# A change to a kernel

A Trainium2 kernel in raw Bass. Each change is traced through the code before it is run; then its result is given, and at the end why.

## The inputs

From the reference program:

~~~python
kernel_name = 'mk_perceiver_d2_seqx_r4_6d7c9e'
~~~

The reference program's inputs, by name, type and shape:

~~~text
x: float32 [1, 128, 256]
ctx_1024: float32 [1, 12544, 256]
mask_BxSxS2_ff1: float32 [1, 128, 12544]
L0_xattn_Wq: float32 [256, 256]
L0_xattn_bq: float32 [256]
L0_xattn_Wk: float32 [256, 256]
L0_xattn_bk: float32 [256]
L0_xattn_Wv: float32 [256, 256]
L0_xattn_bv: float32 [256]
L0_attn_ln1_w: float32 [256]
L0_attn_ln1_b: float32 [256]
L0_attn_q_w: float32 [64, 256]
L0_attn_q_b: float32 [64]
L0_attn_k_w: float32 [64, 256]
L0_attn_k_b: float32 [64]
L0_attn_v_w: float32 [256, 256]
L0_attn_v_b: float32 [256]
L0_attn_o_w: float32 [256, 256]
L0_attn_o_b: float32 [256]
L0_attn_ln2_w: float32 [256]
L0_attn_ln2_b: float32 [256]
L0_attn_f1_w: float32 [1024, 256]
L0_attn_f1_b: float32 [1024]
L0_attn_f2_w: float32 [256, 1024]
L0_attn_f2_b: float32 [256]
L0_ffn_w_gate: float32 [1024, 256]
L0_ffn_w_up: float32 [1024, 256]
L0_ffn_w_down: float32 [256, 1024]
L1_xattn_Wq: float32 [256, 256]
L1_xattn_bq: float32 [256]
L1_xattn_Wk: float32 [256, 256]
L1_xattn_bk: float32 [256]
L1_xattn_Wv: float32 [256, 256]
L1_xattn_bv: float32 [256]
L1_xattn_Wo: float32 [256, 256]
L1_xattn_bo: float32 [256]
L1_attn_time_decay: float32 [256]
L1_attn_time_first: float32 [256]
L1_attn_time_mix: float32 [256]
L1_attn_combined_mix: float32 [256]
L1_attn_Wk: float32 [256, 256]
L1_attn_Wv: float32 [256, 256]
L1_attn_Wr: float32 [256, 256]
L1_attn_Wo: float32 [256, 256]
L1_ffn_w1: float32 [1024, 256]
L1_ffn_conv_w: float32 [1024, 1, 3]
L1_ffn_conv_b: float32 [1024]
L1_ffn_w2: float32 [256, 1024]
~~~

## The kernel

This version passes the check below. Parts that the changes do not touch are left out, as marked.

~~~python
from contextlib import ExitStack
import concourse.bass as bass
from concourse import mybir
ALU = mybir.AluOpType
ACT = mybir.ActivationFunctionType
F32 = mybir.dt.float32
BF16 = mybir.dt.bfloat16
AX_X = mybir.AxisListType.X
P = 128
D = 256
DC = D // P
H = 16
# ... lines 13 to 16 left out
NB = SK // KB
HALF = KB // 2
VW = 32
FF = 1024
FC = FF // P
FEAT = 64
QKV = 2 * FEAT + D
ROUND = 12582912.0
MASK_SCALE = 1e-4
LN_EPS = 1e-5
# ... lines 27 to 31 left out
def perceiver(nc, a, out):
    with ExitStack() as ctx:
        def sb(name, shape, dt=F32):
            return ctx.enter_context(nc.sbuf_tensor(name, shape, dt))
        signals = {}
        def sig(name):
            if name not in signals:
                signals[name] = ctx.enter_context(nc.semaphore(name))
            return signals[name]
        ps_scores = ctx.enter_context(nc.psum_tensor("ps_scores", [P, 4, 512], F32))
        ps_max = ctx.enter_context(nc.psum_tensor("ps_max", [P, 2, 512], F32))
        ps_proj = ctx.enter_context(nc.psum_tensor("ps_proj", [P, 512], F32))
# ... lines 44 to 51 left out
        probs = sb("probs", [P, 4, 8 * P])
# ... lines 53 to 67 left out
        ones = sb("ones", [P, P])
# ... lines 69 to 75 left out
        bv = [sb(f"bv{l}", [P, D]) for l in range(2)]
        bo = sb("bo", [P, D])
        tern = [sb(f"tern{n}", [P, 2 * FF], BF16) for n in range(5)]
        small = sb("small", [P, 96])
        stat = sb("stat", [P, 64])
        xs = [sb(f"x{n}", [P, D]) for n in range(2)]
        xn = sb("xn", [P, D])
# ... lines 83 to 86 left out
        def cut(r, sizes):
            at, got = 0, []
# ... lines 89 to 93 left out
        def three(x, n=DC):
            return x.rearrange("p (c t) -> p c t", c=n)
        w_qkv, w_o, w_f1, w_f2, b_qkv, b_o, b_f2 = cut(room_w, [DC * QKV, DC * D, DC * FF, FC * D, QKV, D, D])
        w_qkv, w_o, w_f1, w_f2 = three(w_qkv), three(w_o), three(w_f1), three(w_f2, FC)
        w_kvro = cut(room_w, [4 * DC * D])[0].rearrange("p (w c n) -> p w c n", w=4, c=DC)
        qf, qz = cut(room_t, [D, 2 * D])
        a0, a1, z, feat, feat_e, feat_t, att, vone, tmp = cut(room_t, [D, D, QKV, P, P, DC * P, P, D + 2, D])
        gelu, big, bigq, bigt = cut(masks, [FF, FF, FF // 2, FF // 2])
        rt, xm, kk, uk, pmax, ev, aa, bb, num, den = cut(
            room_t, [DC * (P + 2), DC * P, DC * P, DC * P, DC * (P + 1), DC * P, DC * (P + 1), DC * (P + 1), DC * P, DC * P])
        dd, ee = cut(masks, [4 * DC * P, 4 * DC * P])
        hp, hc, hs = [three(x, FC) for x in cut(masks, [FC * (P + 2), FC * P, FC * P])]
        hq, hqt = [x.bitcast(BF16) for x in cut(room_t, [FF // 2, FF // 2])]
        b_f1, conv_w, conv_b = small[:, 0:8], small[:, 8:32].rearrange("p (c w) -> p c w", c=FC), small[:, 32:40]
# ... lines 108 to 114 stand in the diff
            at = 2 * FF * n if n < 3 else 4 * DC * D + 2 * FF * (n - 3)
            return room_w[:, at:at + 2 * FF]
        PIECE = 512
        PIECES = 2 * FF // PIECE
# ... lines 119 to 165 left out
        def sums_turned_in(m, t):
            return in_stage(m, t) == SUMS_AT and stage(m, t) > STAGES_OF[m // NB][0]
        def late_bank(m, t):
# ... lines 169 to 175 stand in the diff
            first, middle = SCORED_AT[l][t], WEIGHED_AT[l][t]
            if m == NB:
# ... lines 178 to 190 left out
        for l in range(2):
# ... lines 192 to 194 left out
            for m in range(NB * l, NB * (l + 1)):
                for t in range(TILES):
                    counts = count_at(m, t)
                    MAXIMA[m, t] = []
                    for k in range(3):
                        here = []
                        for to, count in zip((m, m + 1, m + 2), counts):
                            at = done.get(to, 0)
# ... lines 203 to 211 stand in the diff
                                read[turn_of] = 2 * H * to + j + 1
                                turn_of = 1 - turn_of
                        MAXIMA[m, t].append(here)
# ... lines 215 to 217 left out
        LENT_VALUES_AT = {5: 2}
        def tiles_of(u):
# ... lines 220 to 225 stand in the diff
            if m == 0:
                return (ps_max[:, j % 2, :], ps_scores[:, j % 2, :])[1 - j // 2 % 2]
# ... lines 228 to 251 left out
        def _(sp):
# ... lines 253 to 255 left out
            def row(dst, name, n, said):
                sp.dma_start(dst, a[name].rearrange("(o n) -> o n", o=1).to_broadcast([P, n])).then_inc(sig(said), 16)
            def col(dst, name):
                sp.dma_start(dst, a[name]).then_inc(sig("consts"), 16)
# ... lines 260 to 266 left out
            def load_mask_t(m):
                need("scores_biased", TILES * (m - 1))
                need("bias_added", 2 * TILES * (m - 1))
                sp.dma_start(three(mask_t[m % 2], TILES), a["mask_t"][:, m]).then_inc(sig(f"mask_t_loaded{m % 2}"), 16)
# ... lines 271 to 278 left out
            sp.dma_start(xs[0][:, :], a["x"]).then_inc(sig("x_loaded"), 16)
# ... lines 280 to 334 left out
        def _(pool):
# ... lines 336 to 355 left out
            def bias(m, part):
# ... lines 357 to 360 left out
            def ternary(i):
                n, step, piece = i // (3 * PIECES), i // PIECES % 3, i % PIECES
                cols = slice(PIECE * piece, PIECE * (piece + 1))
# ... lines 364 to 368 left out
                if step == 0:
                    ins = nc.gpsimd.tensor_scalar(w, w, w_scale[:, n:n + 1], -1.0, ALU.mult, ALU.max)
                elif step == 1:
                    ins = nc.gpsimd.tensor_scalar(w, w, 1.0, ROUND, ALU.min, ALU.add)
                else:
                    ins = nc.gpsimd.tensor_scalar(tern[n][:, cols], w, ROUND, None, ALU.subtract)
# ... lines 375 to 388 left out
            def max_change(m):
                pool.wait_ge(sig("max_chain"), 2 * m + 2)
                need("decay_ready", m - 1)
                nc.gpsimd.tensor_tensor(by_head(max_step[m % 2]), run_max(m - 1), run_max(m), ALU.subtract).then_inc(sig("max_changes"), 1)
            def decay_sums(m):
                pool.wait_ge(sig("decay_ready"), m + 1)
                need("acc_added", m)
                nc.gpsimd.tensor_tensor(acc[:, :, :], acc[:, :, :], decay[m % 2][:, :].unsqueeze(2).to_broadcast([P, H, HD + 1]),
                                        ALU.mult).then_inc(sig("acc_decayed"), 1)
            for half in range(2):
                cols = slice(HALF * half, HALF * (half + 1))
                pool.wait_ge(sig("k_copied"), half + 1)
                nc.gpsimd.tensor_copy(k_high[0][:, 0, cols], k_full[0][:, 0, cols]).then_inc(sig("first_high"), 1)
# ... lines 402 to 436 left out
            for c in range(DC):
                nc.gpsimd.tensor_scalar(three(uk)[:, c, :], three(kk)[:, c, :], first_t[:, c:c + 1], None, ALU.add).then_inc(sig("first_added"), 1)
            pool.wait_ge(sig("exps"), 2)
            pool.wait_ge(sig("aa_ready"), DC)
            nc.gpsimd.tensor_tensor(three(uk), three(aa)[:, :, 0:P], ee[:, 0:D].rearrange("p (c t) -> p c t", c=DC), ALU.mult).then_inc(sig("numerator"), 1)
# ... lines 442 to 447 stand in the diff
            done = FC - len(CONV_SPLIT)
            for k in (0, 2):
                for c in range(len(CONV_SPLIT), FC):
                    tap = nc.gpsimd.tensor_scalar(xn[:, 0:P], hp[:, c, k:P + k], conv_w[:, c, k:k + 1], None, ALU.mult)
                    tap.then_inc(sig("pool_conv"), 1)
                    pool.wait_ge(sig("pool_conv"), done + 1)
                    nc.gpsimd.tensor_tensor(hc[:, c, :], hc[:, c, :], xn[:, 0:P], ALU.add).then_inc(sig("pool_conv"), 1)
# ... lines 455 to 457 left out
        def _(act):
            def need(name, value):
# ... lines 460 to 466 stand in the diff
                nc.scalar.activation(stat[:, 30:31], ones[:, 0:1], ACT.Sqrt).then_inc(sig("table_loaded"), 1)
            def turned(k, src, dst):
                act.wait_ge(sig("turned"), k + 1)
                nc.scalar.copy(dst, src).then_inc(sig("turned_copied"), 1)
            def abs_sum(n):
                act.wait_ge(sig(f"tern_loaded{n}"), 16)
                act.wait_ge(sig("abs_sums"), n)
                nc.scalar.activation(tern[n][:, :], w_stage(n), ACT.Abs, accum_out=w_sum[:, n:n + 1]).then_inc(sig("abs_sums"), 1)
            def keys_out(m, j, bank=ps_proj):
# ... lines 476 to 480 left out
                cols = slice(HALF * half, HALF * (half + 1))
                nc.scalar.activation(k_full[m % 3][:, oc, cols], bank[:, 0:HALF], ACT.Identity,
                                     bias=bk[m // NB][:, oc:oc + 1]).then_inc(sig("k_copied"), 1)
            def values_out(m, u, bank=ps_proj):
                act.wait_ge(sig("v_ready"), PAIRS * m + u + 1)
                at = tiles_of(u)
                need("pv_done", TILES * (m - 2) + at.stop)
                nc.scalar.copy(values[m % 2][:, at, :, 0:HD],
                               bank[:, 0:D * (at.stop - at.start)].rearrange("p (t h d) -> p t h d", h=H, d=HD)).then_inc(sig("v_copied"), 1)
# ... lines 490 to 504 left out
            def copy_second(T):
                act.wait_ge(sig("scores_ready"), 2 * T + 2)
                need("pv_done", T - 1)
                for k in range(2):
                    nc.scalar.copy(prob(T, 1)[:, 512 * k:512 * (k + 1)], ps_scores[:, 2 + k, :]).then_inc(sig("scores_copied"), 1)
# ... lines 510 to 518 left out
                nc.scalar.activation(prob(T, half), scores_half(T, half), ACT.Exp).then_inc(sig(f"exp_done{half}"), 1)
            def stage_sums(m, t):
# ... lines 521 to 527 stand in the diff
                if rowed(m, t):
                    rows_out(rowed(m, t), ps_scores[:, 0, :])
# ... lines 530 to 534 left out
            def between_out(*units):
                for u in units:
                    what, m, j = BETWEEN[u]
                    (keys_out if what == "k" else values_out)(m, j, between_bank(u))
            for l in range(2):
# ... lines 540 to 546 left out
                nc.scalar.activation(q_high[:, :, :, :].rearrange("p c z q -> p (c z q)"), ps_max[:, 1, :], ACT.Identity,
                                     scale=1.0 if l else MASK_SCALE).then_inc(sig("q_copied"), 1)
# ... lines 549 to 567 left out
                for n in range(NB):
                    m = NB * l + n
                    for t in range(TILES):
                        T = TILES * m + t
                        if l == 0 and is_last(m):
                            if t == 0:
                                stage_sums(m, t)
# ... lines 575 to 577 left out
                            projected(m, t)
                        elif l == 0:
# ... lines 580 to 585 stand in the diff
                            exp_in_place(T, 1)
                        else:
# ... lines 588 to 591 left out
                        if rowed(m, t):
                            max_out(rowed(m, t))
# ... lines 594 to 603 stand in the diff
                    between_out(4)
                    act.wait_ge(sig("feat_turned"), 1)
                    nc.scalar.copy(feat_t[0:FEAT, :], ps_max[0:FEAT, 0, 0:D]).then_inc(sig("feat_t_ready"), 1)
                    turned(2, ps_max[:, 0, 0:D], xn_t[:, :, :].rearrange("p c t -> p (c t)"))
                    between_out(5)
                    ln_root(3)
# ... lines 610 to 612 left out
                    for c in range(FC):
                        act.wait_ge(sig("f1_ready"), 4 * (c // 4) + 4)
                        nc.scalar.activation(three(gelu, FC)[:, c, :], ps_scores[:, c // 4, 128 * (c % 4):128 * (c % 4) + 128],
                                             ACT.Gelu, bias=b_f1[:, c:c + 1]).then_inc(sig("gelu_ready"), 1)
                    act.wait_ge(sig("table_loaded"), 1)
                    root_table()
                    ln_root(4)
                    act.wait_ge(sig("table_loaded"), 2)
                    nc.scalar.activation(stat[:, 30:31], ones[:, 0:1], ACT.Silu).then_inc(sig("table_loaded"), 1)
                    between_out(8, 9)
                    act.wait_ge(sig("xq_turned"), 1)
# ... lines 624 to 629 stand in the diff
                    for half in range(2):
                        act.wait_ge(sig("hq_turned"), half + 1)
                        nc.scalar.copy(bigt.bitcast(BF16)[:, 512 * half:512 * (half + 1)], hidden_bank(half)).then_inc(sig("hq_ready"), 1)
            turned(5, ps_max[:, 0, 0:D], xn_t[:, :, :].rearrange("p c t -> p (c t)"))
            ln_root(6)
            act.wait_ge(sig("turned"), 7)
            nc.scalar.copy(three(rt)[:, :, 1:P + 1], ps_max[:, 1, 0:D].rearrange("p (c t) -> p c t", c=DC)).then_inc(sig("turned_copied"), 1)
            act.wait_ge(sig("turned_copied"), 7)
            nc.scalar.activation(three(xm)[:, 1, :], three(rt)[:, 1, 1:P + 1], ACT.Identity, scale=t_mix[:, 1:2]).then_inc(sig("xm_begun"), 1)
# ... lines 639 to 641 left out
            nc.scalar.activation(num, ps_scores[:, 2, 0:D], ACT.Exp, scale=-1.0).then_inc(sig("r_exp"), 1)
# ... lines 643 to 647 left out
            nc.scalar.activation(stat[:, 30:31], ones[:, 0:1], ACT.Silu).then_inc(sig("table_loaded"), 1)
            act.wait_ge(sig("gq_turned"), 1)
            nc.scalar.copy(xn_t[:, :, :].rearrange("p c t -> p (c t)").bitcast(BF16)[:, 0:D], ps_max[:, 0, :].bitcast(BF16)[:, 0:D]).then_inc(sig("gq_ready"), 1)
            for c in CONV_SPLIT:
                act.wait_ge(sig("hidden_ready"), c // 4 + 1)
                nc.scalar.activation(hc[:, c, :], hp[:, c, 1:P + 1], ACT.Identity, scale=conv_w[:, c, 1:2],
                                     bias=conv_b[:, c:c + 1]).then_inc(sig("conv_first"), 1)
# ... lines 655 to 664 left out
        def _(dve):
            links = [0]
            def link(ins):
                links[0] += 1
                ins.then_inc(sig("dve_link"), 1)
                dve.wait_ge(sig("dve_link"), links[0])
            def note(ins):
                links[0] += 1
                ins.then_inc(sig("dve_link"), 1)
            def out_(ins, name, value=1):
                ins.then_inc(sig(name), 1)
                dve.wait_ge(sig(name), value)
# ... lines 677 to 680 left out
            def ln(k, src, dst, then):
                link(v.bn_stats(stat[:, 0:6], src))
                v.bn_aggr(stat[:, 6:8], stat[:, 0:6]).then_inc(sig("ln_var"), 1)
                dve.wait_ge(sig("ln_std"), k + 1)
                link(v.reciprocal(stat[:, 10:11], stat[:, 9:10]))
                ins = v.tensor_scalar(dst, src, stat[:, 6:7], stat[:, 10:11], ALU.subtract, ALU.mult)
                if then:
# ... lines 688 to 705 stand in the diff
                    note(v.tensor_reduce(stat[:, 12 + 16 * half:13 + 16 * half], src(half), AX_X, ALU.max, apply_absolute_value=True))
                dve.wait_ge(sig("dve_link"), links[0])
                link(v.tensor_scalar(stat[:, 13:14], stat[:, 12:13], stat[:, 28:29], 1e-5, ALU.max, ALU.max))
                link(v.reciprocal(stat[:, 14:15], stat[:, 13:14]))
                link(v.tensor_scalar(stat[:, 15:16], stat[:, 14:15], 127.0, None, ALU.mult))
                for half in range(2):
                    cols = slice(512 * half, 512 * (half + 1))
                    rounded(src(half), tmp_big(FF)[:, cols], dst[:, cols]).then_inc(sig(name), 1)
                note(v.tensor_scalar(stat[:, at:at + 1], stat[:, 13:14], 1.0 / 127.0, w_inv[:, w:w + 1], ALU.mult, ALU.mult))
                dve.wait_ge(sig("dve_link"), links[0])
            def tmp_big(width):
                return probs[:, 0, 0:width]
            def maximum(m, j):
# ... lines 719 to 723 left out
                if m < NB:
# ... lines 725 to 727 left out
                    ins = v.tensor_tensor_reduce(unread[:, j % 2, :], max_bank(m, j)[:, 0:HALF], mask_n[m % 2][:, HALF * half:HALF * (half + 1)],
                                                 1.0, -3e38, ALU.add, ALU.max, tile_max[:, h, half:half + 1])
                else:
                    ins = v.tensor_reduce(tile_max[:, h, half:half + 1], max_bank(m, j)[:, 0:HALF], AX_X, ALU.max)
                ins.then_inc(sig("max_free"), 1)
            def pair_maximum(m, i):
# ... lines 734 to 737 left out
                v.tensor_reduce(tile_max[:, :, half].rearrange("p (c g z) -> p c g z", c=DC, z=2)[:, c, g:g + 2, zz],
                                pair_bank(i)[:, :, 0:HALF], AX_X, ALU.max).then_inc(sig("max_free"), 2)
            def chain(m):
# ... lines 741 to 743 left out
                ins = v.tensor_reduce(block_max[:, :], tile_max[:, :, 0:1] if first else tile_max[:, :, :], AX_X, ALU.max)
                if m < NB:
                    link(ins)
                    ins = v.tensor_scalar(block_max[:, :], block_max[:, :], 1 / MASK_SCALE, -1 / MASK_SCALE, ALU.mult, ALU.add)
                ins.then_inc(c, 1)
# ... lines 749 to 752 left out
                need("max_changes", m)
                v.tensor_tensor(run_max(m), by_head(block_max), run_max(m - 1), ALU.max).then_inc(c, 1)
# ... lines 755 to 761 stand in the diff
                for n in (3, 4):
                    dve.wait_ge(sig(f"tern_loaded{n}"), 16)
                    v.tensor_reduce(w_sum[:, n:n + 1], w_stage(n), AX_X, ALU.add, apply_absolute_value=True).then_inc(sig("late_sums"), 1)
            def late_ternary(n):
                w = w_stage(n)
                link(v.tensor_scalar(w, w, w_scale[:, n:n + 1], -1.0, ALU.mult, ALU.max))
                link(v.tensor_scalar(w, w, 1.0, ROUND, ALU.min, ALU.add))
                v.tensor_scalar(tern[n][:, :], w, ROUND, None, ALU.subtract).then_inc(sig("late_ternary"), 1)
# ... lines 770 to 784 left out
            def bias_last(m, t):
# ... lines 786 to 788 left out
                for half in (1, 0):
                    dve.wait_ge(sig("scores_ready"), 2 * T + 1 + half)
                    v.tensor_tensor(prob(T, half).rearrange("p (h q) -> p h q", h=8),
                                    scores_in(T, half).rearrange("p a (h q) -> p (a h) q", q=P),
                                    three(mask_t[m % 2], TILES)[:, t, :].unsqueeze(1).to_broadcast([P, 8, P]),
                                    ALU.add).then_inc(sig("last_biased"), 1)
# ... lines 795 to 800 stand in the diff
                x_in = xs[l]
                ln(5 * l, x_in[:, :], xn[:, :], ("xn_ready", l + 1))
# ... lines 803 to 807 left out
                for zz in range(2):
                    v.tensor_scalar(qz5[:, zz, :, zz, :], qf.rearrange("p (e z d) -> p e z d", z=2, d=HD)[:, :, zz, :],
                                    HD ** -0.5, None, ALU.mult).then_inc(sig("qz_ready"), 1)
# ... lines 811 to 820 left out
                for n in range(NB):
                    m = NB * l + n
                    for t in range(TILES):
# ... lines 824 to 828 left out
                            bias_last(m, t)
                        elif l == 0:
# ... lines 831 to 840 stand in the diff
                            weight_scales(ps_proj[:, 0:2], slice(3, 5), "late_w_sums")
                            late_ternary(3)
                            late_ternary(4)
                        for k, j in behind_weighing:
# ... lines 845 to 850 stand in the diff
                            maximum(k, j)
                        if chained_late(m, t):
                            chain(chained(m, t))
                add_sums(STAGES_OF[l][1] - 1)
                dve.wait_ge(sig("acc_added"), STAGES_OF[l][1])
                link(v.reciprocal(rden[:, :], acc[:, :, HD]))
# ... lines 857 to 869 stand in the diff
                    out_(v.tensor_scalar(feat_e, z[:, 0:P], 0.0, None, ALU.min), "feat_min")
                    v.memset(vone[:, D:D + 1], 1.0)
                    v.tensor_copy(vone[:, 0:D], z[:, 2 * FEAT:QKV]).then_inc(sig("v_one"), 1)
                    dve.wait_ge(sig("feat_exp"), 1)
                    out_(v.scalar_tensor_tensor(out=feat, in0=z[:, 0:P], scalar=0.0, in1=feat_e, op0=ALU.max, op1=ALU.add), "feat_ready")
# ... lines 875 to 884 left out
                    ln(3, a1, xn[:, :], None)
                    dve.wait_ge(sig("ln2_loaded"), 32)
                    link(v.tensor_tensor(xn[:, :], xn[:, :], lnw[:, 0, :], ALU.mult))
                    out_(v.tensor_tensor(xn[:, :], xn[:, :], lnw[:, 1, :], ALU.add), "ln2_applied")
                    link(v.tensor_tensor(tmp, a1, b_f2, ALU.add))
# ... lines 890 to 897 stand in the diff
                        dve.wait_ge(sig("silu_ready"), 1 + half)
                        link(v.scalar_tensor_tensor(out=big[:, cols], in0=ps_scores[:, 2 + half, :], scalar=stat[:, 21:22],
                                                    in1=gelu[:, cols], op0=ALU.mult, op1=ALU.mult))
                    quant_halves(lambda half: big[:, 512 * half:512 * (half + 1)], bigq.bitcast(BF16), 2, 22, gated, "hq_made")
                    dve.wait_ge(sig("down_ready"), 1)
                    out_(v.scalar_tensor_tensor(out=xs[1][:, :], in0=ps_proj[:, 0:D], scalar=stat[:, 22:23], in1=x2,
                                                op0=ALU.mult, op1=ALU.add), "mid_free")
            out_(v.tensor_tensor(xn[:, :], probs[:, 1, 0:D], bv[1][:, :], ALU.add), "ov_ready")
            x4, x5, x6 = xs[0][:, :], xs[1][:, :], xs[0][:, :]
# ... lines 907 to 910 left out
            v.memset(three(aa)[:, :, 0:1], 0.0).then_inc(sig("mix_made"), 1)
            v.memset(three(bb)[:, :, 0:1], 0.0)
            v.tensor_scalar(one_mix, t_mix, -1.0, 1.0, ALU.mult, ALU.add)
            v.tensor_scalar(decay_t, t_decay, 1.0 / P, None, ALU.mult).then_inc(sig("mix_made"), 1)
            v.tensor_scalar(first_t, t_first, 1.0 / P, None, ALU.mult).then_inc(sig("mix_made"), 1)
# ... lines 916 to 920 left out
            for c in range(DC):
# ... lines 922 to 927 left out
                ins = v.scalar_tensor_tensor(out=xm3[:, c, :], in0=(before, after)[c], scalar=c_mix[:, c:c + 1], in1=xm3[:, c, :],
                                             op0=ALU.mult, op1=ALU.add)
                ins.then_inc(sig("xm_ready"), 1)
# ... lines 931 to 941 left out
            v.tensor_tensor(d4[:, 3], kk3, pm3[:, :, 1:P + 1], ALU.subtract).then_inc(sig("exponents"), 1)
# ... lines 943 to 945 left out
            v.tensor_tensor(d4[:, 1], uk3, three(den), ALU.subtract).then_inc(sig("exponents"), 1)
# ... lines 947 to 951 left out
            for c in range(DC):
                v.tensor_tensor_scan(three(aa)[:, c, 1:P + 1], e4[:, 2, c], three(ev)[:, c, :], 0.0, ALU.mult, ALU.add).then_inc(sig("aa_ready"), 1)
            for c in range(DC):
                note(v.tensor_tensor_scan(three(bb)[:, c, 1:P + 1], e4[:, 2, c], e4[:, 3, c], 0.0, ALU.mult, ALU.add))
            dve.wait_ge(sig("dve_link"), links[0])
            dve.wait_ge(sig("exps"), 2)
            dve.wait_ge(sig("aa_ready"), DC)
            v.tensor_tensor(three(ev), vps, e4[:, 1], ALU.mult).then_inc(sig("ev_ready"), 1)
# ... lines 960 to 974 stand in the diff
                dve.wait_ge(sig("w1_ready"), half + 1)
                v.tensor_tensor(hp[:, 4 * half:4 * half + 4, 1:P + 1], ps_scores[:, half, :].rearrange("p (c t) -> p c t", t=P),
                                step_row.unsqueeze(1).to_broadcast([P, 4, P]), ALU.mult).then_inc(sig("hidden_ready"), 1)
            dve.wait_ge(sig("hidden_ready"), 2)
            for chunks in (CONV_SPLIT[0:FC // 2], CONV_SPLIT[FC // 2:]):
                for c in chunks:
                    dve.wait_ge(sig("conv_first"), c + 1)
                    v.scalar_tensor_tensor(out=hc[:, c, :], in0=hp[:, c, 0:P], scalar=conv_w[:, c, 0:1], in1=hc[:, c, :],
                                           op0=ALU.mult, op1=ALU.add).then_inc(sig("conv_mid"), 1)
                for c in chunks:
                    dve.wait_ge(sig("conv_mid"), c + 1)
                    v.scalar_tensor_tensor(out=hc[:, c, :], in0=hp[:, c, 2:P + 2], scalar=conv_w[:, c, 2:3], in1=hc[:, c, :],
                                           op0=ALU.mult, op1=ALU.add).then_inc(sig("conv_done"), 1)
# ... lines 988 to 991 left out
            v.scalar_tensor_tensor(out=x6, in0=ps_proj[:, 0:D], scalar=stat[:, 26:27], in1=x5,
                                   op0=ALU.mult, op1=ALU.add).then_inc(sig("result"), 1)
        @block.tensor
        def _(pe):
            mm, tr = nc.tensor.matmul, nc.tensor.transpose
# ... lines 997 to 1003 left out
            def project(dst, w, src=xn_t):
                for c in range(DC):
                    last = mm(dst, src[:, c, :], w[:, c, :], start=(c == 0), stop=(c == DC - 1))
                return last
            def values_in(m, u, bank=ps_proj):
                l, at = m // NB, tiles_of(u)
# ... lines 1010 to 1054 left out
            def scores(m, t):
# ... lines 1056 to 1059 left out
                    pe.wait_ge(sig("k_copied"), 4 * m + 4)
                if t - 1 in LENT_VALUES_AT and values_in_block(m + 1):
# ... lines 1062 to 1067 stand in the diff
                    pe.wait_ge(sig("last_biased"), 2 * t - 1)
                    if t == 1:
# ... lines 1070 to 1118 left out
            def proj_free(then):
                if read_by[0]:
                    pe.wait_ge(sig(read_by[0][0]), read_by[0][1])
                read_by[0] = then
            def lent(m, t):
                if m == NB - 1:
                    pe.wait_ge(sig("last_biased"), 2 * t)
                else:
                    pe.wait_ge(sig("scores_biased" if m < NB else "exp_done0"), TILES * m + t + 1)
                return ps_scores[:, 0, :]
# ... lines 1129 to 1164 left out
            for l in range(2):
                pe.wait_ge(sig("xn_ready"), l + 1)
                turn(xn, ps_max[:, 0, :]).then_inc(sig("turned"), 1)
# ... lines 1168 to 1171 left out
                project(ps_proj[:, 0:D], wq[l]).then_inc(sig("q_ready"), 1)
# ... lines 1173 to 1211 left out
                for n in range(NB):
                    m = NB * l + n
                    for t in range(TILES):
                        scores(m, t)
# ... lines 1216 to 1225 stand in the diff
                        if t > 0:
                            weigh(m, t - 1)
                        elif n > 0:
                            weigh(m - 1, TILES - 1)
                        for k, j in behind_weighing:
# ... lines 1231 to 1236 stand in the diff
                            mm(ps_proj[:, 0:2], ones[:, :], w_sum[:, 3:5], start=True, stop=True).then_inc(sig("late_w_sums"), 1)
                        projections(m, t)
# ... lines 1239 to 1254 left out
                if l == 0:
                    pe.wait_ge(sig("mid_weights"), 16 * 9)
                    pe.wait_ge(sig("ln1_applied"), 1)
                    turn(xn, ps_max[:, 0, :]).then_inc(sig("turned"), 1)
                    pe.wait_ge(sig("turned_copied"), 2)
                    project(ps_proj[:, 0:QKV], w_qkv).then_inc(sig("qkv_ready"), 1)
# ... lines 1261 to 1266 left out
                    mm(ps_proj[:, 0:P], feat_t[0:FEAT, P:2 * P], feat_t[0:FEAT, 0:P], start=True, stop=True).then_inc(sig("att_ready"), 1)
                    pe.wait_ge(sig("att_masked"), 1)
                    pe.wait_ge(sig("v_one"), 1)
                    mm(ps_proj[:, 0:D + 1], att, vone[:, 0:D + 1], start=True, stop=True).then_inc(sig("num_ready"), 1)
# ... lines 1271 to 1274 left out
                    project(ps_proj[:, 0:D], w_o).then_inc(sig("o_ready"), 1)
                    between_in(6, 7)
                    pe.wait_ge(sig("ln2_applied"), 1)
                    turn(xn, ps_max[:, 0, :]).then_inc(sig("turned"), 1)
# ... lines 1279 to 1289 left out
                    pe.wait_ge(sig("xq_made"), 1)
# ... lines 1291 to 1305 left out
                    for half in range(2):
                        pe.wait_ge(sig("hq_made"), half + 1)
                        for c in range(4):
                            at = 512 * half + P * c
# ... lines 1310 to 1319 left out
            turn(xn, ps_max[:, 0, :]).then_inc(sig("turned"), 1)
            pe.wait_ge(sig("turned_copied"), 6)
            project(ps_proj[:, 0:D], wo).then_inc(sig("wo_ready"), 1)
            idle_products(3)
            pe.wait_ge(sig("rn_ready"), 1)
            turn(xn, ps_max[:, 1, :]).then_inc(sig("turned"), 1)
# ... lines 1326 to 1328 left out
            for n in (0, 2, 1):
                for o in range(DC):
                    for c in range(DC):
                        last = mm(ps_scores[:, n, P * o:P * (o + 1)], w_kvro[:, n, c, P * o:P * (o + 1)],
# ... lines 1333 to 1345 stand in the diff
            gqt = xn_t[:, :, :].rearrange("p c t -> p (c t)").bitcast(BF16)
            for c in range(FC):
                for k in range(DC):
                    last = mm(ps_scores[:, c // 4, P * (c % 4):P * (c % 4 + 1)], tern[3][:, FF * k + P * c:FF * k + P * (c + 1)],
# ... lines 1350 to 1369 left out
def laid_out(inputs):
    import numpy as np
    def cols(w):
# ... lines 1373 to 1419 left out
~~~

## The check

Each version is built for the chip and then run in the instruction-level simulator with its race detector on. The run must end, and the outputs must be finite and agree with the reference within bounds. A version can fail by a data race, a semaphore race, a deadlock, NaN or inf, wrong values, a read of memory that it has not written, or a refusal by the build. The simulator fills memory that was never written with NaN and refuses most reads of bytes that still belong to an earlier tile. The race detector takes semaphore waits and drains, with what follows from them, as order. Queue order serves between TensorE's matmuls and transposes, except in the row-tile case below; on another engine it does not order a compute instruction's write after an earlier compute instruction's read, whatever the distance. It also counts as data races, when nothing orders them, two engines on one PSUM bank and 32-partition quadrant, reads included; two matmuls from different row tiles of one tiling mode into one bank and quadrant; and two Pool instructions in which different Q7 cores both read or both write the same 16 partitions, the cores being counted from each operand's start partition. A wait on an engine's compute instruction covers its earlier compute instructions. Most reads of SBUF or PSUM bytes last written under another tensor's name are refused, padding included.

## Change 1, to the kernel above

~~~diff
--- before.py
+++ after.py
@@ -108,7 +108,7 @@
         t_decay, t_first, t_mix, c_mix = (small[:, 40 + 2 * n:42 + 2 * n] for n in range(4))
         one_mix, decay_t, first_t = (small[:, 48 + 2 * n:50 + 2 * n] for n in range(3))
         w_sum, w_mean, w_scale = small[:, 56:61], small[:, 61:66], small[:, 66:71]
-        w_inv, ln_eps = small[:, 71:76], small[:, 77:78]
+        w_inv, ln_eps, ln_eps2 = small[:, 71:76], small[:, 77:78], small[:, 78:79]
         step_row = probs[:, 2, 0:P]
         W_NAMES = ["L0_ffn_w_gate", "L0_ffn_w_up", "L0_ffn_w_down", "L1_ffn_w1", "L1_ffn_w2"]
         def w_stage(n):
@@ -169,7 +169,7 @@
             return m < NB and (t >= LAST_AT or m > 0 and t == SUMS_AT)
         def before_mask(m, t, count):
             return 0 if late_bank(m, t) else count if m == 0 or m >= NB else min(count, 1)
-        LAST_AT, SUMS_AT = 5, 1
+        LAST_AT, SUMS_AT, WEIGHTS_AT = 5, 1, 2
         def count_at(m, t):
             l, n = divmod(m, NB)
             own, now, ahead = (0, 0, 0), (0, 0, 0), (0, 0, 0)
@@ -203,9 +203,10 @@
                             here += [(to, j) for j in range(at, at + count[k])]
                             if count[k]:
                                 done[to] = at + count[k]
-                        two = m > 0 and k == 0 and len(here) == 2
+                        swapped = k == 0 and len(here) == 2 and (m == 0 or m >= NB and sum(count[1] for count in counts) == 2)
+                        two = m > 0 and k == 0 and len(here) == 2 and not swapped
                         for i, (to, j) in enumerate(here):
-                            if i == 0 and (two or k == 0 and late_bank(m, t) or len(here) == 3):
+                            if i == 0 and (two or k == 0 and late_bank(m, t) or len(here) == 3) or i == 1 and swapped:
                                 MAX_BANK[to, j] = 2
                             else:
                                 MAX_BANK[to, j], MAX_AFTER[to, j] = turn_of, read[turn_of]
@@ -220,6 +221,7 @@
             return (slice(0, 2), slice(2, 4), slice(4, 5), slice(5, 7))[u]
         CHAIN_AT, ROWS_AT = 5, 6
         LATE_AT = 4
+        BIAS_AT = 3
         def first_bank(u):
             return (ps_scores[:, 2, :], ps_scores[:, 3, :], ps_out)[u % 3]
         def max_bank(m, j):
@@ -442,6 +444,9 @@
             pool.wait_ge(sig("numerator"), 1)
             pool.wait_ge(sig("ev_ready"), 1)
             nc.gpsimd.tensor_tensor(uk, uk, ev, ALU.add).then_inc(sig("numerator"), 1)
+            pool.wait_ge(sig("numerator"), 2)
+            pool.wait_ge(sig("den_inverse"), 1)
+            nc.gpsimd.tensor_tensor(three(num)[:, 0, :], three(uk)[:, 0, :], three(den)[:, 0, :], ALU.mult).then_inc(sig("wkv_first"), 1)
             pool.wait_ge(sig("hidden_ready"), 2)
             for c in range(len(CONV_SPLIT), FC):
                 nc.gpsimd.tensor_scalar(hc[:, c, :], hp[:, c, 1:P + 1], conv_w[:, c, 1:2], conv_b[:, c:c + 1], ALU.mult, ALU.add).then_inc(sig("pool_conv"), 1)
@@ -460,7 +465,11 @@
                 if value > 0:
                     act.wait_ge(sig(name), value)
             def ln_root(k):
+                act.wait_ge(sig("ln_var"), k + 1 - int(k > 1))
+                nc.scalar.activation(stat[:, 9:10], stat[:, 7:8], ACT.Sqrt, bias=ln_eps).then_inc(sig("ln_std"), 1)
+            def ln_root_twice(k):
                 act.wait_ge(sig("ln_var"), k + 1)
+                nc.scalar.activation(stat[:, 31:32], stat[:, 7:8], ACT.Sqrt, bias=ln_eps2, scale=1.0 + LN_EPS).then_inc(sig("ln_std"), 1)
                 nc.scalar.activation(stat[:, 9:10], stat[:, 7:8], ACT.Sqrt, bias=ln_eps).then_inc(sig("ln_std"), 1)
             def root_table():
                 act.wait_ge(sig("ones_set"), 1)
@@ -521,7 +530,7 @@
                 if in_stage(m, t) == 0 and stage(m, t) > STAGES_OF[m // NB][0]:
                     sums_out(stage(m, t) - 1)
             def lent_out(m, t):
-                if not (m == NB - 1 and t == 0):
+                if m >= NB:
                     stage_sums(m, t)
                 if t in LENT_VALUES_AT and values_in_block(m + 1):
                     values_out(m + 1, LENT_VALUES_AT[t], ps_scores[:, 0, :])
@@ -580,6 +589,7 @@
                             copy_second(T)
                             if T == 0:
                                 abs_sum(2)
+                            stage_sums(m, t)
                             exp_in_place(T, 0)
                             lent_out(m, t)
                             projected(m, t)
@@ -594,10 +604,8 @@
                 sums_out(STAGES_OF[l][1] - 1)
                 if l == 0:
                     root_table()
-                    ln_root(1)
-                    between_out(0, 1)
-                    ln_root(2)
-                    between_out(2, 3)
+                    ln_root_twice(1)
+                    between_out(0, 1, 2, 3)
                     turned(1, ps_max[:, 0, 0:D], xn_t[:, :, :].rearrange("p c t -> p (c t)"))
                     act.wait_ge(sig("feat_min"), 1)
                     nc.scalar.activation(feat_e, feat_e, ACT.Exp).then_inc(sig("feat_exp"), 1)
@@ -624,6 +632,7 @@
                     nc.scalar.copy(bigt.bitcast(BF16)[:, 0:D], ps_max[:, 0, :].bitcast(BF16)[:, 0:D]).then_inc(sig("xq_ready"), 1)
                     for half in range(2):
                         act.wait_ge(sig("gate_ready"), half + 1)
+                        act.wait_ge(sig("scales_made"), 2)
                         nc.scalar.activation(gelu[:, 512 * half:512 * (half + 1)], ps_scores[:, half, :], ACT.Silu,
                                              scale=stat[:, 20:21]).then_inc(sig("silu_ready"), 1)
                     between_out(10, 11, 12)
@@ -688,18 +697,27 @@
                     out_(ins, then[0], then[1])
                 else:
                     link(ins)
-            def quant(src, width, dst, wn, at):
-                link(v.tensor_reduce(stat[:, 12:13], src, AX_X, ALU.max, apply_absolute_value=True))
-                link(v.tensor_scalar(stat[:, 13:14], stat[:, 12:13], 1e-5, None, ALU.max))
+            def ln_quant(k, src, dst, wn, at, name):
+                link(v.bn_stats(stat[:, 0:6], src))
+                ins = v.bn_aggr(stat[:, 6:8], stat[:, 0:6])
+                ins.then_inc(sig("ln_var"), 1)
+                dve.wait_ge(sig("ln_var"), k)
+                link(v.tensor_scalar(xn[:, :], src, stat[:, 6:7], None, ALU.subtract))
+                note(v.tensor_reduce(stat[:, 12:13], xn[:, :], AX_X, ALU.max, apply_absolute_value=True))
+                dve.wait_ge(sig("ln_std"), k + 1)
+                link(v.reciprocal(stat[:, 10:11], stat[:, 9:10]))
+                link(v.tensor_scalar(stat[:, 13:14], stat[:, 12:13], stat[:, 10:11], 1e-5, ALU.mult, ALU.max))
                 link(v.reciprocal(stat[:, 14:15], stat[:, 13:14]))
-                link(v.tensor_scalar(stat[:, 15:16], stat[:, 14:15], 127.0, None, ALU.mult))
+                link(v.tensor_scalar(stat[:, 15:16], stat[:, 14:15], 127.0, stat[:, 10:11], ALU.mult, ALU.mult))
+                rounded(xn[:, :], tmp_big(D), dst).then_inc(sig(name), 1)
                 for n, w in enumerate(wn):
-                    note(v.tensor_scalar(stat[:, at + n:at + n + 1], stat[:, 13:14], 1.0 / 127.0, w_inv[:, w:w + 1], ALU.mult, ALU.mult))
-                return rounded(src, tmp_big(width), dst)
+                    v.tensor_scalar(stat[:, at + n:at + n + 1], stat[:, 13:14], 1.0 / 127.0, w_inv[:, w:w + 1],
+                                    ALU.mult, ALU.mult).then_inc(sig("scales_made"), 1)
+                dve.wait_ge(sig(name), 1)
+                dve.wait_ge(sig("scales_made"), (2, 3)[k > 4])
             def rounded(src, big_tmp, dst):
                 link(v.tensor_scalar(big_tmp, src, stat[:, 15:16], ROUND, ALU.mult, ALU.add))
-                link(v.tensor_scalar(big_tmp, big_tmp, ROUND, -128.0, ALU.subtract, ALU.max))
-                return v.tensor_scalar(dst, big_tmp, 127.0, None, ALU.min)
+                return v.tensor_scalar(dst, big_tmp, ROUND + 127.0, ROUND, ALU.min, ALU.subtract)
             def quant_halves(src, dst, w, at, arrived, name):
                 for half in range(2):
                     arrived(half)
@@ -755,7 +773,7 @@
                 dve.wait_ge(c, 2 * m + 2)
             def weight_scales(sums, cols, ready):
                 dve.wait_ge(sig(ready), 1)
-                link(v.tensor_scalar(w_mean[:, cols], sums, 1.0 / (FF * D), 1e-5, ALU.mult, ALU.max))
+                out_(v.tensor_scalar(w_mean[:, cols], sums, 1.0 / (FF * D), 1e-5, ALU.mult, ALU.max), "w_read", 1 + cols.start // 3)
                 link(v.reciprocal(w_scale[:, cols], w_mean[:, cols]))
                 out_(v.tensor_copy(w_inv[:, cols], w_mean[:, cols]), "w_scaled", 1 + cols.start // 3)
             def late_sums():
@@ -795,6 +813,7 @@
             out_(v.memset(ones[:, :], 1.0), "ones_set")
             link(v.memset(minus16[:, :], -1.0))
             link(v.memset(ln_eps, LN_EPS))
+            link(v.memset(ln_eps2, LN_EPS * LN_EPS))
             dve.wait_ge(sig("x_loaded"), 16)
             hd = lambda t: t.rearrange("p (h d) -> p h d", h=H)
             for l in range(2):
@@ -831,10 +850,11 @@
                             bias_first(m, t)
                         for k, j in behind_scores[early:]:
                             maximum(k, j)
-                        if m == 0 and t == SUMS_AT:
-                            weight_scales(ps_proj[:, 0:3], slice(0, 3), "w_sums")
                         if sums_turned_in(m, t) and is_last(m):
                             add_sums(stage(m, t) - 1)
+                        if (m, t) == (BIAS_AT, 2):
+                            dve.wait_ge(sig("consts"), 16 * 13)
+                            note(v.tensor_tensor(xs[0][:, :], xs[0][:, :], bv[0][:, :], ALU.add))
                         if m == BLOCKS - 1 and t == SUMS_AT:
                             late_sums()
                         if m == BLOCKS - 1 and t == LATE_AT:
@@ -845,6 +865,8 @@
                             maximum(k, j)
                         if sums_turned_in(m, t) and not is_last(m):
                             add_sums(stage(m, t) - 1, ps_scores[:, 0, :])
+                        if (m, t) == (0, WEIGHTS_AT):
+                            weight_scales(ps_scores[:, 0, 0:3], slice(0, 3), "w_sums")
                         if chained(m, t) and not chained_late(m, t):
                             chain(chained(m, t))
                         for k, j in ahead:
@@ -857,13 +879,18 @@
                 link(v.tensor_tensor(hd(probs[:, 1, 0:D]), acc[:, :, 0:HD], rden[:, :].unsqueeze(2).to_broadcast([P, H, HD]), ALU.mult))
                 if l == 0:
                     x1, x2 = xs[1][:, :], xs[0][:, :]
-                    link(v.tensor_tensor(probs[:, 1, 0:D], probs[:, 1, 0:D], bv[0][:, :], ALU.add))
                     link(v.tensor_tensor(x1, probs[:, 1, 0:D], x_in[:, :], ALU.add))
-                    ln(1, x1, a0, None)
-                    ln(2, a0, xn[:, :], None)
-                    dve.wait_ge(sig("consts"), 16 * 11)
+                    link(v.bn_stats(stat[:, 0:6], x1))
+                    v.bn_aggr(stat[:, 6:8], stat[:, 0:6]).then_inc(sig("ln_var"), 1)
+                    dve.wait_ge(sig("ln_std"), 2)
+                    link(v.reciprocal(stat[:, 32:33], stat[:, 31:32]))
+                    link(v.tensor_scalar(xn[:, :], x1, stat[:, 6:7], stat[:, 32:33], ALU.subtract, ALU.mult))
+                    dve.wait_ge(sig("consts"), 16 * 13)
                     link(v.tensor_tensor(xn[:, :], xn[:, :], lnw[:, 0, :], ALU.mult))
                     out_(v.tensor_tensor(xn[:, :], xn[:, :], lnw[:, 1, :], ALU.add), "ln1_applied")
+                    dve.wait_ge(sig("ln_std"), 3)
+                    link(v.reciprocal(stat[:, 10:11], stat[:, 9:10]))
+                    link(v.tensor_scalar(a0, x1, stat[:, 6:7], stat[:, 10:11], ALU.subtract, ALU.mult))
                     dve.wait_ge(sig("mid_weights"), 16 * 9)
                     dve.wait_ge(sig("qkv_ready"), 1)
                     link(v.tensor_tensor(z, ps_proj[:, 0:QKV], b_qkv, ALU.add))
@@ -890,8 +917,7 @@
                     link(v.tensor_tensor(tmp, tmp, x1, ALU.add))
                     dve.wait_ge(sig("f2_ready"), 1)
                     link(v.tensor_tensor(x2, ps_proj[:, 0:D], tmp, ALU.add))
-                    ln(4, x2, xn[:, :], None)
-                    out_(quant(xn[:, :], D, bigq.bitcast(BF16)[:, 0:D], (0, 1), 20), "xq_made")
+                    ln_quant(4, x2, bigq.bitcast(BF16)[:, 0:D], (0, 1), 20, "xq_made")
                     def gated(half):
                         cols = slice(512 * half, 512 * (half + 1))
                         dve.wait_ge(sig("gate_ready"), 3 + half)
@@ -960,15 +986,15 @@
             link(v.tensor_tensor(three(den), three(bb)[:, :, 0:P], e4[:, 0], ALU.mult))
             link(v.tensor_tensor(three(den), three(den), e4[:, 1], ALU.add))
             link(v.scalar_tensor_tensor(out=den, in0=num, scalar=1.0, in1=den, op0=ALU.add, op1=ALU.mult))
-            link(v.reciprocal(den, den))
+            v.reciprocal(three(den)[:, 0, :], three(den)[:, 0, :]).then_inc(sig("den_inverse"), 1)
+            link(v.reciprocal(three(den)[:, 1, :], three(den)[:, 1, :]))
             dve.wait_ge(sig("numerator"), 2)
-            out_(v.tensor_tensor(num, uk, den, ALU.mult), "wkv_ready")
+            v.tensor_tensor(three(num)[:, 1, :], three(uk)[:, 1, :], three(den)[:, 1, :], ALU.mult).then_inc(sig("wkv_ready"), 1)
             dve.wait_ge(sig("rwkv_ready"), 1)
             link(v.tensor_tensor(x5, ps_proj[:, 0:D], x4, ALU.add))
-            ln(7, x5, xn[:, :], None)
             v.memset(hp[:, :, 0:1], 0.0)
             v.memset(hp[:, :, P + 1:P + 2], 0.0)
-            out_(quant(xn[:, :], D, hq[:, 0:D], (3,), 24), "gq_made")
+            ln_quant(7, x5, hq[:, 0:D], (3,), 24, "gq_made")
             dve.wait_ge(sig("step_rows"), 1)
             link(v.tensor_copy(step_row, ps_proj[:, 0:P]))
             for half in range(2):
@@ -1062,6 +1088,8 @@
                     pe.wait_ge(sig("v_copied"), PAIRS * (m + 1) + LENT_VALUES_AT[t - 1] + 1)
                 if t > 0 and sums_turned_in(m, t - 1) and not is_last(m):
                     pe.wait_ge(sig("acc_added"), stage(m, t))
+                if (m, t - 1) == (0, WEIGHTS_AT):
+                    pe.wait_ge(sig("w_read"), 1)
                 spare = is_last(m) and t > 0
                 if m < NB and spare:
                     pe.wait_ge(sig("max_free"), 2 * H * NB)
@@ -1216,10 +1244,6 @@
                         behind_scores, behind_weighing, ahead = MAXIMA[m, t]
                         for k, j in behind_scores:
                             maximum(k, j)
-                        if m == 0 and t == SUMS_AT:
-                            proj_free(("w_scaled", 1))
-                            pe.wait_ge(sig("abs_sums"), 3)
-                            mm(ps_proj[:, 0:3], ones[:, :], w_sum[:, 0:3], start=True, stop=True).then_inc(sig("w_sums"), 1)
                         if sums_turned_in(m, t) and is_last(m):
                             proj_free(("acc_added", stage(m, t)))
                             turn_sums(stage(m, t) - 1)
@@ -1231,6 +1255,9 @@
                             maximum(k, j)
                         if sums_turned_in(m, t) and not is_last(m):
                             turn_sums(stage(m, t) - 1, lent(m, t))
+                        if (m, t) == (0, WEIGHTS_AT):
+                            pe.wait_ge(sig("abs_sums"), 3)
+                            mm(lent(m, t)[:, 0:3], ones[:, :], w_sum[:, 0:3], start=True, stop=True).then_inc(sig("w_sums"), 1)
                         if m == BLOCKS - 1 and t == LATE_AT:
                             proj_free(("w_scaled", 2))
                             pe.wait_ge(sig("late_sums"), 2)
@@ -1333,13 +1360,16 @@
                                   three(xm)[:, c, :], start=(c == 0), stop=(c == DC - 1))
                 last.then_inc(sig("krv_ready"), 1)
             idle_products(19)
+            pe.wait_ge(sig("wkv_first"), 1)
+            mm(ps_proj[:, 0:D], three(num)[:, 0, :], w_kvro[:, 3, 0, :], start=True, stop=False)
             pe.wait_ge(sig("wkv_ready"), 1)
-            project(ps_proj[:, 0:D], w_kvro[:, 3], three(num)).then_inc(sig("rwkv_ready"), 1)
+            mm(ps_proj[:, 0:D], three(num)[:, 1, :], w_kvro[:, 3, 1, :], start=False, stop=True).then_inc(sig("rwkv_ready"), 1)
             idle_products(9)
             pe.wait_ge(sig("gq_made"), 1)
             for c in range(DC):
                 last = tr(ps_max[:, 0, :].bitcast(BF16)[:, P * c:P * (c + 1)], hq[:, P * c:P * (c + 1)], ident16[:, :])
             last.then_inc(sig("gq_turned"), 1)
+            pe.wait_ge(sig("scales_made"), 3)
             tr(ps_proj[:, 0:P], stat[:, 24:25].to_broadcast([P, P]), ident[:, :]).then_inc(sig("step_rows"), 1)
             pe.wait_ge(sig("gq_ready"), 1)
             pe.wait_ge(sig("late_ternary"), 1)
~~~

### Trace

1. The hunks in order.
 - `ln_eps2` is placed at `small[:, 78:79]`.
 - `WEIGHTS_AT` = 2 and `BIAS_AT` = 3 are new.
 - Maxima with `swapped` put item 1, not item 0, in bank code 2.
 - Pool makes chunk 0 of `num` and signals `wkv_first`.
 - `ln_root` renumbers its waits; `ln_root_twice` writes `stat[:, 31:32]` and 9:10.
 - `lent_out` does `stage_sums` only for m >= NB. The first layer calls it before `exp_in_place(T, 0)`.
 - The ACT order after layer 0 changes, and a `scales_made` wait is added.
 - `ln_quant` replaces `ln` plus `quant`; `rounded` loses a step.
 - `w_read` is new. The `ln_eps2` memset is added.
 - The weight sums move from `ps_proj` at t=1 to `ps_scores[:, 0, 0:3]` at t=2.
 - `bv[0]` is folded into `xs[0]` at (3, 2). The `consts` wait goes from 16*11 to 16*13.
 - The two layer norms after attention are fused.
 - The WKV reciprocal and product are split by chunk, and the PE projection with them.
 - PE waits on `w_read` and on `scales_made` 3.

2. New columns. `small` has 96 columns. `w_inv` ends at 76, `ln_eps` is 77, `ln_eps2` is 78. The memset is linked on DVE before the later `ln_var` increment that ACT waits for, so the bias bytes are written and ordered. `stat` has 64 columns; 31 and 32 meet neither `quant_halves` (12, 28) nor the table column 30. All are fp32 `[P, 1]` SBUF operands.

3. Do the `ln_var` counts still match? DVE increments are ln 0: 1, fused: 2, ln 3: 3, quant 4: 4, ln 5: 5, ln 6: 6, quant 7: 7. ACT waits `k + 1 - int(k > 1)`: 1, then 2 in the twice form, then 3, 4, 5, 6, 7. `ln_quant` itself waits `k`: 4 and 7. `ln_std` goes 1, then 2 and 3, then 4 to 8, against waits of `k + 1`. The counts agree.

4. Fused norm. With v the variance, the second norm divides by sqrt(v/(v+e)+e), so the total is sqrt(v(1+e)+e*e). ACT computes `scale=1.0 + LN_EPS` with bias e*e. DVE waits `ln_std` 2 before reading column 31 and 3 before reading column 9. `a0` uses `stat[:, 6:7]`, which is untouched until ln 3. The next write of `stat[:, 6:8]` follows the `ln_std` 3 wait, so ACT's reads are done. ACT's write of column 9 follows `ln_var` 2, after the linked reciprocal of ln 0.

5. `ln_quant` values. xn = x - mean, column 13 = max(amax*rstd, 1e-5), column 15 = 127/col13 * rstd, giving the same quantised value. The noted reduce of column 12 is covered by the following `link(v.reciprocal(...))`, whose count includes it. The scales use column 13 after its link. `rounded`: ROUND + 127 = 12583039 is below 2^24 and exact. The lower clamp is missing, but |value| is at most about 127. Correct values follow.

6. Can readers meet unfinished scales? The first call increments `scales_made` to 2, the second to 3. DVE waits `(2, 3)[k > 4]`; ACT waits 2 before `scale=stat[:, 20:21]`; PE waits 3 before transposing `stat[:, 24:25]`. `xq_made` and `gq_made` now fire before the scales, and those waits cover it.

7. WKV split. Pool's product needs `numerator` 2 and `den_inverse` 1, both waited for. DVE's reads of `num` in the linked `scalar_tensor_tensor` precede `den_inverse`. Pool writes chunk 0 and DVE chunk 1, disjoint. DVE inverts chunk 1 while Pool reads chunk 0. PE waits `wkv_first` for its start=True matmul and `wkv_ready` for the second, so both chunks are ordered. Earlier DVE reads of `ps_proj` lie before `den_inverse`, so the bank is free. The hp memsets fall after `numerator` 2, and `hidden_ready` waits cover them.

8. Weight sums in `ps_scores` bank 0. `lent(0, 2)` waits `scores_biased` 3, so DVE's bias read of tile 2 is done. PE also waits `abs_sums` 3; ACT issues `abs_sum(2)` at T == 0. DVE reads after `w_sums`, then raises `w_read`. `scores(0, 3)` has `(m, t - 1) == (0, WEIGHTS_AT)` and waits `w_read` 1. LENT values use t=5, and ACT copies banks 2 and 3. DVE and PE place the step at the same point, after the maxima behind weighing. Late use: `w_read` value 1 + 3//3 = 2 matches its second increment. Pool's `w_scaled` wait sits in omitted lines; a ternary piece placed before an early bias could matter, and this cannot be settled.

9. `stage_sums` move. For a middle block at t=0, ACT needs the last weighing of the block before. PE does it after `scores(m, 0)`, and that weighing needs only exps of the previous tile, already issued. DVE's bias does not need the new exp, so no cycle shows. At m = NB-1, t=0, the explicit call remains. At t>0 there is a call only if a stage starts there; `late_bank` ties SUMS_AT to `t` itself for m < NB, so in the first layer stages likely start at t=0. Nothing is lost.

10. Swapped banks. If there were two items at k=0 for m=0 and t>=5, `late_bank` would give item 0 code 2 and `swapped` would give item 1 code 2 as well. Would that overwrite? `maximum` on PE is omitted, but `proj_free` is the protocol for ps_proj: it waits for the last reader. Sharing then serialises. DVE takes its mask first there, so no cycle appears. This rests on omitted bodies.

11. `xs[0]` plus `bv[0]`. Its earlier reads are DVE's linked norm; its next reader is `x1 = probs + x_in`, and later links cover the noted write. The separate bv add is gone, so the bias is counted once. `consts` 16*13 must be reachable by (3, 2); the SP list of loads is omitted. The old code read `bv[0]` before its own 11 wait, which does not prove thirteen.

12. Weighing: all printed counts, formulas and bank hand-overs close. Residual risks are the `consts` total, Pool's ternary position (a deadlock if wrong) and a possible doubled code 2. The riskiest new access is the matmul into `ps_scores` bank 0, closed by `lent` before it and `pe.wait_ge(sig("w_read"), 1)` after it. The forecast is a pass.

Verdict before the run: it passes the check (chance of passing: 70 in 100).

### Result

The version passed the check.

## Why change 1 passed

A near version failed with a data race:

~~~text
RaceCondition: Single-core race (core 0)
READ(stat) without proper synchronization with prior op WRITE(stat) which is DVE instruction #1117, but this READ is only synchronized with DVE instructions through #1116.
Prior Instruction I-5489 : DVE TensorScalarPtr out=[dt.float32@stat_set+20:[[64, 128], [1, 1]]] in=[dt.float32@stat_set+13:[[64, 128], [1, 1]], 0.007874015748031496, dt.float32@small_set+71:[[96, 128], [1, 1]]] op0=AluOpType.mult reverse0=False op1=AluOpType.mult reverse1=False apply_transpose=False is_tensor_scalar_addr=False is_scalar_tensor_tensor=False is_tensor_tensor_scan=False negate_second_output=False  update:S[dve_link]++1
[cut]
~~~

From that version to this one (the hunks that bear on the fault; one other is left out):

~~~diff
--- before.py
+++ after.py
@@ -633,4 +633,5 @@
                     for half in range(2):
                         act.wait_ge(sig("gate_ready"), half + 1)
+                        act.wait_ge(sig("scales_made"), 2)
                         nc.scalar.activation(gelu[:, 512 * half:512 * (half + 1)], ps_scores[:, half, :], ACT.Silu,
                                              scale=stat[:, 20:21]).then_inc(sig("silu_ready"), 1)
@@ -697,5 +698,5 @@
                 else:
                     link(ins)
-            def ln_quant(k, src, dst, wn, at):
+            def ln_quant(k, src, dst, wn, at, name):
                 link(v.bn_stats(stat[:, 0:6], src))
                 ins = v.bn_aggr(stat[:, 6:8], stat[:, 0:6])
@@ -709,8 +710,10 @@
                 link(v.reciprocal(stat[:, 14:15], stat[:, 13:14]))
                 link(v.tensor_scalar(stat[:, 15:16], stat[:, 14:15], 127.0, stat[:, 10:11], ALU.mult, ALU.mult))
-                ins = rounded(xn[:, :], tmp_big(D), dst)
+                rounded(xn[:, :], tmp_big(D), dst).then_inc(sig(name), 1)
                 for n, w in enumerate(wn):
-                    note(v.tensor_scalar(stat[:, at + n:at + n + 1], stat[:, 13:14], 1.0 / 127.0, w_inv[:, w:w + 1], ALU.mult, ALU.mult))
-                return ins
+                    v.tensor_scalar(stat[:, at + n:at + n + 1], stat[:, 13:14], 1.0 / 127.0, w_inv[:, w:w + 1],
+                                    ALU.mult, ALU.mult).then_inc(sig("scales_made"), 1)
+                dve.wait_ge(sig(name), 1)
+                dve.wait_ge(sig("scales_made"), (2, 3)[k > 4])
             def rounded(src, big_tmp, dst):
                 link(v.tensor_scalar(big_tmp, src, stat[:, 15:16], ROUND, ALU.mult, ALU.add))
@@ -915,5 +918,5 @@
                     dve.wait_ge(sig("f2_ready"), 1)
                     link(v.tensor_tensor(x2, ps_proj[:, 0:D], tmp, ALU.add))
-                    out_(ln_quant(4, x2, bigq.bitcast(BF16)[:, 0:D], (0, 1), 20), "xq_made")
+                    ln_quant(4, x2, bigq.bitcast(BF16)[:, 0:D], (0, 1), 20, "xq_made")
                     def gated(half):
                         cols = slice(512 * half, 512 * (half + 1))
@@ -992,5 +995,5 @@
             v.memset(hp[:, :, 0:1], 0.0)
             v.memset(hp[:, :, P + 1:P + 2], 0.0)
-            out_(ln_quant(7, x5, hq[:, 0:D], (3,), 24), "gq_made")
+            ln_quant(7, x5, hq[:, 0:D], (3,), 24, "gq_made")
             dve.wait_ge(sig("step_rows"), 1)
             link(v.tensor_copy(step_row, ps_proj[:, 0:P]))
@@ -1367,4 +1370,5 @@
                 last = tr(ps_max[:, 0, :].bitcast(BF16)[:, P * c:P * (c + 1)], hq[:, P * c:P * (c + 1)], ident16[:, :])
             last.then_inc(sig("gq_turned"), 1)
+            pe.wait_ge(sig("scales_made"), 3)
             tr(ps_proj[:, 0:P], stat[:, 24:25].to_broadcast([P, P]), ident[:, :]).then_inc(sig("step_rows"), 1)
             pe.wait_ge(sig("gq_ready"), 1)
~~~

It holds because every reader of the quantisation scales now waits for the scale writes themselves. In `ln_quant`, `rounded(...)` raises `xq_made` first, and only then do the `tensor_scalar` writes fill `stat[:, 20:21]` and `stat[:, 21:22]`. The base kernel's `quant` issued the scales before `rounded`, so `xq_made` covered them.

The near version kept the new order but marked the scales only with `note`, that is `dve_link`. Its message names the DVE write of `stat_set+20` from `stat_set+13`, instruction #1117, and a read ordered only through #1116. #1116 is likely the last `rounded` instruction, which carries `xq_made`. The cut message does not name the reader. It is likely ACT's Silu with `scale=stat[:, 20:21]`, reached through PE from `xq_made` to `gate_ready`.

The rule comes from the check and the message: a wait on an engine's compute instruction covers that one and its earlier compute instructions, never the next. Here two scale writes bring `scales_made` to 2. `act.wait_ge(sig("scales_made"), 2)` covers the Silu, and DVE's own wait covers its read of column 21. The third write makes 3, and `pe.wait_ge(sig("scales_made"), 3)` guards the transpose of `stat[:, 24:25]`. The near version had the same gap there; that read is not run, since the run stopped earlier.

On a chip. No chip run of this version is shown, and a pass in the simulator leaves that open.

The trace in hindsight. Step 6 decided it: it saw that `xq_made` and `gq_made` fire before the scales and matched the waits 2, 2 or 3, and 3.
Recounted and right: `ln_var` 1 to 7, `ln_std` up to 8, `scores_biased` 3, `w_read` 1 and 2.
Steps 8 to 11 rested partly on left-out lines: Pool's ternary position, where stages start, the PE `maximum` body and what code 2 means, and the `consts` loads. The pass settles these for the simulator: no deadlock, no race, values within bounds.

To carry over. When a change moves small scale writes behind the instruction whose semaphore used to cover them, list every engine that reads each scale and check that it waits, itself or through another engine, on an increment of the scale write or of a later compute instruction of the writing engine, or is ordered by an explicit drain.
